# A change to a kernel

A Trainium2 kernel in raw Bass. Each change is traced through the code before it is run; then its result is given, and at the end why.

## The inputs

The reference program's inputs, by name, type and shape:

~~~text
L0_attn_z: float32 [4, 512, 128]
L0_attn_Wqkv: float32 [128, 384]
L0_attn_Wout: float32 [128, 128]
L0_ffn_centroids: float32 [8, 128]
L0_ffn_Wp: float32 [128, 128]
L0_ffn_bp: float32 [128]
L0_ffn_W1: float32 [8, 128, 512]
L0_ffn_b1: float32 [8, 512]
L0_ffn_W2: float32 [8, 512, 128]
L0_ffn_b2: float32 [8, 128]
L1_attn_Wq: float32 [128, 128]
L1_attn_bq: float32 [128]
L1_attn_Wk: float32 [128, 8]
L1_attn_bk: float32 [8]
L1_attn_Wv: float32 [128, 8]
L1_attn_bv: float32 [8]
L1_attn_Wo: float32 [128, 128]
L1_attn_bo: float32 [128]
L1_ffn_w_gate: float32 [352, 128]
L1_ffn_w_up: float32 [352, 128]
L1_ffn_w_down: float32 [128, 352]
~~~

## The kernel

This version passes the check below. Parts that the changes do not touch are left out, as marked.

~~~python
from contextlib import ExitStack
import concourse.bass as bass
import numpy as np
from concourse import mybir
F32 = mybir.dt.float32
BF16 = mybir.dt.bfloat16
I32 = mybir.dt.int32
ALU = mybir.AluOpType
ACT = mybir.ActivationFunctionType
AX = mybir.AxisListType
P = 128
B, T, D = 4, 512, 128
NB = T // P
NT = B * NB
H, DK = 16, 8
HG = 4
G = H // HG
VW = 32
E, F, FC = 8, 512, 4
I = 352
# ... lines 21 to 24 left out
KR = 96
# ... lines 26 to 29 left out
S_BANK = (0, 1)
ST_BANK = (2, 4)
O_BANK = 6
M_BANK = 7
S_UNITS = [(0, (0, 1, 2, 3)), (1, (0, 1)), (1, (2, 3))] + [(2, (j,)) for j in range(HG)] + [
    (3, (j,)) for j in range(HG)]
NS = len(S_UNITS)
KB_AT = {0: (0, 512), 1: (512, 384), 3: (896, 128), 2: (1024, 256)}
PW = 1280
NV = HG + 1
# ... lines 40 to 46 stand in the diff
        o = []
# ... lines 48 to 68 stand in the diff
                ahead = ahead[:1] + [("LOADB", 0, g - 2)] * (g >= 2)
            o += [(n, b, k, 0) for n, b, k in ahead if b < B]
        steps.append(o)
    return first, steps
ROUTING = [("LN", "NORM"), ("XT",), ("XH", "SQ"), ("DOT", "ROUTE"), (), (), ("CT",), ("BB",)]
def experts_order(b):
    o = []
    for e in range(E):
        for f in range(FC):
            o.append(("H", b, e, f))
            if b or e:
                o.append(("Y", b - (e == 0), (e - 1) % E, f))
        if b + 1 < B:
            o += [(n, b + 1, 0, 0) for n in ROUTING[e] if n != "BB"]
        if e == 0 and b:
            o.append(("BB", b, 0, 0))
# ... lines 85 to 104 stand in the diff
def network_order():
    def of(stage, steps):
        return [(stage, *step) for step in steps]
    def upto(steps, mark):
        at = steps.index(mark)
        return steps[:at], steps[at:]
    (first0, steps0), (first1, steps1) = attention_order(0), attention_order(1)
# ... lines 112 to 119 stand in the diff
    head, experts[0] = experts[0][:4 * FC], experts[0][4 * FC:]
    head[FC:FC] = of("M", [("CT", 0, 0, 0), ("BB", 0, 0, 0)])
# ... lines 122 to 135 stand in the diff
    with ctx:
        def sb(name, shape, dt=F32):
            return ctx.enter_context(nc.sbuf_tensor(name, shape, dt))
        def sem(name):
            return ctx.enter_context(nc.semaphore(name))
        ps = ctx.enter_context(nc.psum_tensor("ps", [P, 8, 512], F32))
        misc = ps[:, M_BANK, :]
        x = sb("x", [P, NT, D])
        xn = sb("xn", [P, NB, D])
# ... lines 145 to 150 left out
        ident = sb("ident", [P, P])
# ... lines 152 to 155 left out
        wqkv_sb = sb("wqkv_sb", [P, 3 * D])
        wq1 = sb("wq1", [P, D])
        wkv1 = sb("wkv1", [P, 2, DK])
        wqp = [sb(f"wqp{n}", [P, D]) for n in range(2)]
        wqs = sb("wqs", [P, D])
        wkp = sb("wkp", [P, D])
        wkr = sb("wkr", [P, SR])
        wks = sb("wks", [P, SR])
        wo_sb = [sb(f"wo_sb{n}", [P, D]) for n in range(2)]
# ... lines 165 to 167 left out
        bob = sb("bob", [P, D])
# ... lines 169 to 175 left out
        stA = sb("stA", [KR, 2, 2 * HG, T], BF16)
# ... lines 177 to 190 left out
        w1_sb = sb("w1_sb", [P, E, F])
        w2_sb = sb("w2_sb", [P, E, FC, D])
# ... lines 193 to 215 left out
        wdT = sb("wdT", [P, 3, D])
# ... lines 217 to 221 left out
        hq = w1f[:, 6 * I:(6 + NB) * I].rearrange("p (t c) -> p t c", t=NB)
# ... lines 223 to 226 left out
        hqT = vraw[:].rearrange("p s t c -> p s (t c)")[:, :, 0:3 * P].rearrange("p s (r c) -> p s r c", r=3)
        dst = nc.dram_tensor("stack_scratch", [B, 2, TERMS, D, T], BF16).ap()
        dmx = nc.dram_tensor("max_scratch", [B, G, 3, HG, T], BF16).ap()
        ld_e = sem("ld_e")
        ld_f = sem("ld_f")
        ld_we = sem("ld_we")
        setup = {n: sem(n) for n in ("su_rows", "su_scale", "su_root", "su_cp", "su_bank", "su_took", "su_wq", "su_rdy")}
        M = {n: sem(n + "_m") for n in "xnT xh xhT sq dot roots1 roots2 r_a r_b comb ct combT bb bbd h ge y acc".split()}
        R = {n: sem(n + "_r") for n in "xs xq hb hg xnT gu si hh hq ht hqT dn done".split()}
        ld_x = [sem(f"ld_x{b}") for b in range(B)]
        ld_fill = sem("ld_fill")
        cleared_a = sem("cleared_a")
        cleared_b = sem("cleared_b")
        ld_w0 = sem("ld_w0")
        ld_w1 = sem("ld_w1")
        made = sem("made")
        made_w = sem("made_w")
# ... lines 244 to 248 left out
        def link(eng, ins):
            which, s = ("dve", dve_seq) if eng is nc.vector else ("pool", pool_seq)
# ... lines 251 to 253 left out
        N = {n: sem(n) for n in ("stat", "norm", "rstd", "xt")}
        both = ("xnT q k v qhi khi qrest krest qmid kmid split vraw va store "
                "sc maxd mt negm mpart mstore st ex pv oTs ot on ont onTs wo xdone").split()
        rotary = "qs ks qf kf qsum ksum kacc kparts rotq rotk".split()
        A = []
        for layer in range(2):
            a = {n: sem(f"{n}_{layer}") for n in both + rotary * layer}
            for n in ("loadA", "loadB", "mload"):
                a[n] = [sem(f"{n}{g}_{layer}") for g in range(G)]
            A.append(a)
        STORES = (6, 3)
        NLA = (2, 1)
        def attention_sync(sp, layer, name, b, g, u):
# ... lines 267 to 278 stand in the diff
            elif name in ("LOADA", "LOADB"):
                st, ld, used, per = (stA, "loadA", "sc", NS) if name == "LOADA" else (stB, "loadB", "st", NV)
                ws = slice((g % 2) * HG, (g % 2 + 1) * HG)
                if name == "LOADA" and i == 0 and layer == 0:
                    sp.wait_ge(cleared_a, 1)
# ... lines 284 to 287 left out
                elif layer:
                    sp.wait_ge(A[0][used], (B * G - 1 + i) * per)
                for c in range(NLA[layer]):
                    sp.dma_start(st[0:SR, c, ws, :],
                                 dst[b, c].rearrange("g (d h) t -> (g d) h t", h=H)[:, hs, :]).then_inc(a[ld][g], 16)
# ... lines 293 to 295 left out
            elif name == "MT":
                sp.wait_ge(a["negm"], i + 1)
                sp.dma_start(dmx[b, g].rearrange("c h t -> (c h) t"), mrow[:]).then_inc(a["mstore"], 16)
        def attention_tensor(pe, take, layer, name, b, g, u):
            a = A[layer]
            i = b * G + g
            if name == "S":
                qb, heads = S_UNITS[u]
                n = i * NS + u
                if u == 0:
                    pe.wait_ge(cleared_a, 1)
# ... lines 307 to 312 left out
                bank = S_BANK[n % 2]
# ... lines 314 to 321 left out
            elif name == "ST":
                n = i * NV + u
                if u == 0:
                    pe.wait_ge(a["loadB"][g], 16 * NLA[layer] * (b + 1))
                    pe.wait_ge(a["mload"][g], 16 * (b + 1))
                    pe.wait_ge(ld_fill, 16)
# ... lines 328 to 338 left out
                if u < HG:
                    pe.matmul(ps[:, base, 0:P], identb[:], mask_kq[:], start=False, stop=True)
                    last = pe.matmul(ps[:, base + 1, :].rearrange("p (a c) -> p a c", a=NB)[:, 0:4:3, :], identb[:],
                                     mask_kq[:].unsqueeze(1).broadcast_to([P, 2, P]), start=False, stop=True)
                else:
                    for c in range(2):
                        last = pe.matmul(ps[:, base + c, :].rearrange("p (h k) -> p h k", h=2)[:, :, 0:P], identb[:],
                                         mask_kq[:].unsqueeze(1).broadcast_to([P, 2, P]), start=False, stop=True)
                last.then_inc(a["st"], 1)
            elif name == "PV":
                pe.wait_ge(a["ex"], (i + 1) * NV)
                if i == 0 and layer == 0:
                    pe.wait_ge(made, MADE)
                pe.wait_ge(a["va"], b + 1)
                if i:
                    pe.wait_ge(a["oTs"], i)
                for kb in range(NB):
                    off, w = KB_AT[kb]
                    for j in range(HG):
                        last = pe.matmul(ps[VW * j:VW * (j + 1), O_BANK, kb * P:T],
# ... lines 359 to 361 left out
            elif name == "MT":
                pe.wait_ge(a["mpart"], i + 1)
                take(a["negm"], i + 1)
# ... lines 365 to 368 left out
            elif name == "XT":
                pe.wait_ge(N["norm"], 2 * B * layer + b + 1)
                take(a["xnT"], b + 1)
                for t in range(NB):
                    last = pe.transpose(misc[:, t * P:(t + 1) * P], xn[:, t, :], ident[:])
# ... lines 374 to 380 stand in the diff
                w = {("Q", 0): wqp[0], ("Q", 1): wqp[1], ("QS", 1): wqs, ("K", 0): wkp, ("K", 1): wkr,
                     ("KS", 1): wks}[name, layer]
                m = w.shape[1]
                pe.matmul(misc[0:m, :], w[:], xnT[:], start=True, stop=True).then_inc(a[name.lower()], 1)
            elif name == "V":
                take(a["vraw"], b + 1)
                w = wqkv_sb[:, 2 * D:3 * D] if layer == 0 else wkv1[:, 1, :]
                m = D if layer == 0 else DK
# ... lines 389 to 391 left out
            elif name == "OT":
                pe.wait_ge(a["oTs"], i + 1)
                take(a["on"], i + 1)
                for t in range(NB):
                    last = pe.transpose(misc[:, t * P:(t + 1) * P], oT[:, t * P:(t + 1) * P], ident[:])
                last.then_inc(a["ot"], 1)
            elif name == "ONT":
                pe.wait_ge(a["on"], (b + 1) * G)
                take(a["onTs"], b + 1)
                for t in range(NB):
                    last = pe.transpose(misc[:, t * P:(t + 1) * P], on[:, t, :], ident[:])
                last.then_inc(a["ont"], 1)
            elif name == "WO":
                pe.wait_ge(a["onTs"], b + 1)
                take(a["xdone"], b + 1)
# ... lines 407 to 410 left out
        def attention_scalar(act, layer, name, b, g, u):
            a = A[layer]
            i = b * G + g
            if name == "ST":
                n = i * NV + u
# ... lines 416 to 427 left out
            elif name == "MT":
# ... lines 429 to 431 left out
                elif layer:
                    act.wait_ge(A[0]["mstore"], 16 * B * G)
                act.activation(mrow[:], misc[0:3 * HG, :], ACT.Copy).then_inc(a["negm"], 1)
            elif name == "XT":
                act.wait_ge(N["xt"], 2 * B * layer + b + 1)
                if b:
                    act.wait_ge(a["v"], b)
                act.activation(xnT[:], misc[:], ACT.Copy).then_inc(a["xnT"], 1)
            elif name in ("Q", "K") and layer == 0:
# ... lines 441 to 443 left out
                act.activation(part[:, "QK".index(name), 0, :], misc[:], ACT.Copy).then_inc(a[name.lower() + "hi"], 1)
            elif name in ("QH", "KH"):
                c, m = "QK".index(name[0]), (P, SR)[name == "KH"]
                act.wait_ge(a[name[0].lower() + "sum"], b + 1)
# ... lines 448 to 451 left out
                elif layer:
                    act.wait_ge(A[0]["store"], 16 * STORES[0] * B)
                act.activation(part[0:m, c, 0, :], q32[0:m, 2 * c, :], ACT.Copy).then_inc(a[name[0].lower() + "hi"], 1)
            elif name in ("QM", "KM"):
                c, m = "QK".index(name[0]), (P, SR)[layer and name == "KM"]
                act.wait_ge(a[name[0].lower() + "rest"], b + 1)
                act.activation(part[0:m, c, 1, :], rest_of(layer, c)[0:m], ACT.Copy).then_inc(a[name[0].lower() + "mid"], 1)
            elif name == "V" and layer == 0:
# ... lines 460 to 462 left out
                act.activation(vraw[:, b % 2].rearrange("p n d -> p (n d)"), misc[:], ACT.Copy).then_inc(a["vraw"], 1)
            elif name == "PV":
# ... lines 465 to 467 left out
                act.activation(oT[:], ps[:, O_BANK, :], ACT.Copy).then_inc(a["oTs"], 1)
            elif name == "ONT":
# ... lines 470 to 472 left out
                act.activation(onT[:], misc[:], ACT.Copy).then_inc(a["onTs"], 1)
        def rest_of(layer, c):
            return q32[:, (c, 2 * c + 1)[layer], :]
        def attention_vector(dve, layer, name, b, g, u):
# ... lines 477 to 479 left out
            if name in ("Q", "K") and layer == 0:
                c = "QK".index(name)
                if b:
                    dve.wait_ge(a["split"], 2 * b)
                dve.wait_ge(a[name.lower() + "hi"], b + 1)
                nc.vector.tensor_tensor(rest_of(0, c), misc, part[:, c, 0, :], ALU.subtract).then_inc(a[name.lower() + "rest"], 1)
# ... lines 486 to 493 left out
            elif name == "Q" and layer:
                dve.wait_ge(a["q"], b + 1)
                if b:
                    dve.wait_ge(a["split"], b)
# ... lines 498 to 507 left out
            elif name == "V" and layer:
# ... lines 509 to 511 left out
                nc.vector.tensor_tensor(vraw[:, b % 2, :, 0:DK], misc[:, 0:NB * DK].rearrange("p (t c) -> p t c", t=NB),
                                        bvb[:].unsqueeze(1).broadcast_to([P, NB, DK]), ALU.add).then_inc(a["vraw"], 1)
# ... lines 514 to 517 left out
                nc.vector.scalar_tensor_tensor(kA[0:SR, b, :], part[0:SR, 1, 2, :], pick_sb[:, 2:3],
                                               kA[0:SR, b, :], ALU.mult, ALU.add).then_inc(a["kacc"], 1)
            elif name == "S":
# ... lines 521 to 531 left out
                if u == NS - 1:
                    dve.wait_ge(a["maxd"], (i + 1) * NS)
# ... lines 534 to 553 left out
            elif name == "WO":
                dve.wait_ge(a["wo"], b + 1)
                if layer:
                    link(nc.vector, nc.vector.tensor_tensor(xs, xs, bob[:].unsqueeze(1).broadcast_to([P, NB, D]), ALU.add))
                nc.vector.tensor_tensor(xs, misc.rearrange("p (t c) -> p t c", t=NB), xs,
                                        ALU.add).then_inc(a["xdone"], 1)
        def attention_gpsimd(pool, layer, name, b, g, u):
            a = A[layer]
            i = b * G + g
            if name == "LN":
                norm_gpsimd(pool, 2 * B * layer + b)
            elif name in ("QM", "KM") and layer == 0:
                c = "QK".index(name[0])
                pool.wait_ge(a[name[0].lower() + "mid"], b + 1)
                nc.gpsimd.tensor_tensor(part[:, c, 2, :], rest_of(0, c), part[:, c, 1, :], ALU.subtract).then_inc(a["split"], 1)
            elif name in ("QS", "KS"):
                c, m = "QK".index(name[0]), (P, SR)[name == "KS"]
# ... lines 571 to 573 left out
                nc.gpsimd.tensor_tensor(whole, whole, other, ALU.add).then_inc(a[name[0].lower() + "sum"], 1)
            elif name in ("QH", "KH"):
                c, m = "QK".index(name[0]), (P, SR)[name == "KH"]
                pool.wait_ge(a[name[0].lower() + "hi"], b + 1)
                nc.gpsimd.tensor_tensor(rest_of(1, c)[0:m], q32[0:m, 2 * c, :], part[0:m, c, 0, :],
                                        ALU.subtract).then_inc(a[name[0].lower() + "rest"], 1)
            elif name in ("QM", "KM"):
                c, m = "QK".index(name[0]), (P, SR)[name == "KM"]
                pool.wait_ge(a[name[0].lower() + "mid"], b + 1)
                nc.gpsimd.tensor_tensor(part[0:m, c, 2, :], rest_of(1, c)[0:m], part[0:m, c, 1, :],
                                        ALU.subtract).then_inc(a["kparts" if c else "split"], 1)
            elif name == "VA":
                pool.wait_ge(a["vraw"], b + 1)
                if b:
                    pool.wait_ge(a["pv"], b * G)
                if layer == 0:
# ... lines 590 to 601 stand in the diff
                pe.wait_ge(setup["su_rows"], 1)
                pe.wait_ge(made_w, 3)
                take(setup["su_took"], 1)
                for k, (row, n) in enumerate(((0, P), (2, P), (3, P), (5, SR), (6, SR))):
                    last = pe.matmul(misc[0:n, k:k + 1], rows[0:1, row, 0:n], ones[0:1, 0:1], start=True, stop=True)
                last.then_inc(bank, 1)
            elif name == "B1":
                pe.wait_ge(ld_e, 16 * 4)
                take(setup["su_took"], 2)
                pe.transpose(misc[:, 0:E * FC], b1n[:], ident[0:E * FC, 0:E * FC]).then_inc(bank, 1)
            elif name == "CENTT":
                take(setup["su_took"], 3)
                pe.wait_ge(setup["su_cp"], 1)
                pe.transpose(misc[:, 0:E], csq[:], ident[0:E, 0:E]).then_inc(bank, 1)
            elif name == "CNORM":
                take(setup["su_took"], 4)
                pe.matmul(misc[:, 0:E], ones[:], cpT2[:], start=True, stop=True).then_inc(bank, 1)
            elif name == "TW":
                pe.wait_ge(setup["su_wq"], c + 1)
                take(setup["su_took"], 5 + c)
                for r in range(3):
                    m = min(P, I - r * P)
                    if c < 2:
                        last = pe.transpose(misc[:, r * P:r * P + m], w_in[0:m, c, r, :], ident[0:m, 0:m])
                    else:
                        last = pe.transpose(misc[0:m, r * P:(r + 1) * P], w_dn[:, r * P:r * P + m], ident[:])
                last.then_inc(bank, 1)
# ... lines 629 to 640 left out
        def on_grid(eng, n, tmp):
            y, m = (tmp[:, k, 0:n] for k in range(2))
            link(eng, eng.tensor_tensor(y, y, m, ALU.add))
            return eng.tensor_tensor(y, y, m, ALU.subtract)
        def scaled(eng, n, out_, sc, tmp):
            return eng.tensor_tensor(out_.rearrange("p (k c) -> p k c", c=BLK),
                                     tmp[:, 0, 0:n].rearrange("p (k c) -> p k c", c=BLK),
                                     sc.unsqueeze(2).broadcast_to([P, n // BLK, BLK]), ALU.mult)
# ... lines 649 to 655 stand in the diff
                dve.wait_ge(bank, 1)
                v.tensor_copy(cols[:, 0:3], misc[:, 0:3])
                v.tensor_copy(cols[0:SR, 3:5], misc[0:SR, 3:5]).then_inc(took, 1)
            elif name == "B1":
                dve.wait_ge(bank, 2)
                v.tensor_copy(b1c[:], misc[:, 0:E * FC]).then_inc(took, 1)
            elif name == "CENT":
                dve.wait_ge(ld_e, 16 * 4)
# ... lines 664 to 670 left out
            elif name == "CENTT":
                dve.wait_ge(bank, 3)
                link(v, v.tensor_copy(cpT[:], misc[:, 0:E]))
                v.tensor_tensor(cpT2[:], cpT[:], cpT[:], ALU.mult).then_inc(took, 1)
            elif name == "CNORM":
                dve.wait_ge(bank, 4)
                link(v, v.tensor_scalar(cn[:, 0, :], misc[:, 0:E], CLIP, None, ALU.min))
                v.tensor_scalar(cn[:, 1, :], cn[:, 0, :], -1.0, 1.0, ALU.mult, ALU.add).then_inc(took, 1)
            elif name == "QW":
# ... lines 680 to 682 left out
                if c == 0:
                    dve.wait_ge(ld_f, 16 * 5)
                    dve.wait_ge(A[0]["pv"], B * G)
# ... lines 686 to 690 left out
            elif name == "TW":
                dve.wait_ge(bank, 5 + c)
                if c < 2:
                    v.tensor_copy(wguT[:, c, :], misc[:, 0:I]).then_inc(took, 1)
                else:
                    v.tensor_copy(wdT[:, 0:2, :].rearrange("p r n -> p (r n)"), misc[:, 0:2 * P])
                    v.tensor_copy(wdT[0:I - 2 * P, 2, :], misc[0:I - 2 * P, 2 * P:3 * P]).then_inc(took, 1)
        def setup_rows_vector(dve):
            v = nc.vector
            dve.wait_ge(ld_w1, 16 * 12)
# ... lines 701 to 718 left out
        def setup_gpsimd(pool, name):
            if name == "CLEAR":
                nc.gpsimd.memset(stB[:].rearrange("p c h t -> p (c h t)"), 0.0).then_inc(cleared_b, 1)
                nc.gpsimd.memset(vA[:].rearrange("p n h c -> p (n h c)"), 0.0).then_inc(made, 1)
                pool.wait_ge(made, 8)
                nc.gpsimd.memset(vA[:, :, :, DK], 1.0).then_inc(made, 1)
                nc.gpsimd.memset(kA[:], 1.0).then_inc(made, 1)
                nc.gpsimd.iota(order8[:], pattern=[[-1, E]], base=E, channel_multiplier=0,
                               allow_small_or_imprecise_dtypes=True).then_inc(made, 1)
                pool.wait_ge(made, MADE)
# ... lines 729 to 732 left out
        def norm_vector(dve, n, name, b, ready):
            xs = x[:, b * NB:(b + 1) * NB, :]
            if name == "LN":
                dve.wait_ge(*ready)
                if n:
                    dve.wait_ge(N["norm"], n)
# ... lines 739 to 744 left out
            else:
                dve.wait_ge(N["rstd"], n + 1)
                if n:
                    dve.wait_ge(N["xt"], n)
# ... lines 749 to 751 left out
                ins.then_inc(N["norm"], 1)
        def norm_gpsimd(pool, n):
            pool.wait_ge(N["stat"], n + 1)
            link(nc.gpsimd, nc.gpsimd.tensor_scalar(veps[:], mv[:, :, 1], EPS_LN, None, ALU.add))
            nc.gpsimd.tensor_tensor(rstd[:], veps[:], half[:, 0:NB], ALU.pow).then_inc(N["rstd"], 1)
        def experts_tensor(pe, take, name, b, e, f):
            if name == "XT":
                pe.wait_ge(N["norm"], B + b + 1)
                take(M["xnT"], b + 1)
                for t in range(NB):
                    last = pe.transpose(misc[:, t * P:(t + 1) * P], xn[:, t, :], ident[:])
                last.then_inc(N["xt"], 1)
            elif name == "XH":
                pe.wait_ge(M["xnT"], b + 1)
                take(M["xhT"], b + 1)
                pe.matmul(misc, wp_sb[:], xmT[:, b % 2, :], start=True, stop=True).then_inc(M["xh"], 1)
            elif name == "DOT":
                pe.wait_ge(M["sq"], b + 1)
                take(M["r_a"], b + 1)
# ... lines 771 to 775 left out
            elif name == "CT":
                pe.wait_ge(M["comb"], b + 1)
                take(M["combT"], b + 1)
                for t in range(NB):
                    last = pe.transpose(misc[0:E, t * P:(t + 1) * P], comb[:, b % 2, t, :], ident[:])
                last.then_inc(M["ct"], 1)
            elif name == "BB":
                pe.wait_ge(M["combT"], b + 1)
                take(M["bbd"], b + 1)
                for t in range(NB):
                    last = pe.matmul(misc[:, t * P:(t + 1) * P], combT[:, t * P:(t + 1) * P], b2_sb[:], start=True, stop=True)
                last.then_inc(M["bb"], 1)
# ... lines 788 to 794 stand in the diff
                pe.matmul(ps[:, ST_BANK[0] + n % 2, :], w1_sb[:, e, f * P:(f + 1) * P], xmT[:, b % 2, :],
                          start=True, stop=True).then_inc(M["h"], 1)
            elif name == "Y":
                m = b * E + e
                if f == 0:
# ... lines 800 to 802 left out
                for c in range(FC):
                    last = pe.matmul(ps[:, ST_BANK[1] + m % 2, f * P:(f + 1) * P], hT[:, (m % 2) * FC + c, f * P:(f + 1) * P],
                                     w2_sb[:, e, c, :], start=(c == 0), stop=(c == FC - 1))
                if f == NB - 1:
                    last.then_inc(M["y"], 1)
        def experts_scalar(act, name, b, e, f):
            if name == "XT":
                act.wait_ge(N["xt"], B + b + 1)
                if b >= 2:
                    act.wait_ge(M["h"], (b - 1) * E * FC)
                act.activation(xmT[:, b % 2, :], misc, ACT.Copy).then_inc(M["xnT"], 1)
            elif name == "XH":
# ... lines 815 to 817 left out
                else:
                    act.wait_ge(setup["su_took"], 2)
                    act.wait_ge(A[0]["split"], 2 * B)
                act.activation(xhT, misc, ACT.Identity, bias=cols[:, 0:1]).then_inc(M["xhT"], 1)
            elif name == "CT":
# ... lines 823 to 825 left out
                act.activation(combT, misc[0:E, :], ACT.Copy).then_inc(M["combT"], 1)
            elif name == "H":
# ... lines 828 to 832 left out
                if n == 0:
                    act.wait_ge(A[0]["pv"], B * G - 1)
                act.activation(hT[:, (m % 2) * FC + f, :], ps[:, ST_BANK[0] + n % 2, :], ACT.Gelu,
                               bias=b1c[:, e * FC + f:e * FC + f + 1]).then_inc(M["ge"], 1)
        def experts_vector(dve, name, b, e, f):
# ... lines 838 to 846 left out
            elif name == "BB":
                dve.wait_ge(M["bb"], b + 1)
                xs = x[:, b * NB:(b + 1) * NB, :]
                v.tensor_tensor(xs, misc.rearrange("p (t c) -> p t c", t=NB), xs, ALU.add).then_inc(M["bbd"], 1)
            elif name == "Y" and f == NB - 1:
# ... lines 852 to 856 left out
                for t in range(NB):
                    xt = x[:, b * NB + t, :]
# ... lines 859 to 861 left out
        def route_vector(dve, b):
# ... lines 863 to 883 left out
            link(v, v.tensor_scalar(b8, b8, EPS_BALL, None, ALU.add))
            link(v, v.reciprocal(c8, b8))
            link(v, v.tensor_tensor(a8, a8, c8, ALU.mult))
            link(v, v.tensor_scalar(a8, a8, 2.0, 1.0, ALU.mult, ALU.add))
            link(v, v.tensor_scalar(a8, a8, 1.0 + EPS_BALL, None, ALU.max))
            for k, oh in enumerate((oh1, oh2)):
# ... lines 890 to 895 left out
                if k == 0:
                    link(v, v.scalar_tensor_tensor(a8, oh, 1e30, a8, ALU.mult, ALU.add))
            link(v, v.tensor_scalar(two[:, 1], two[:, 0], -1.0, None, ALU.add))
            v.scalar_tensor_tensor(two[:, 2], two[:, 0], 1.0, two[:, 1], ALU.add, ALU.mult).then_inc(M["r_b"], 1)
            dve.wait_ge(M["roots2"], b + 1)
            link(v, v.tensor_tensor(two[:, 0], two[:, 0], two[:, 3], ALU.add))
            link(v, v.tensor_tensor(s_, two[:, 0, :, 0], two[:, 0, :, 1], ALU.add))
# ... lines 903 to 908 left out
            v.tensor_tensor(comb[:, b % 2], oh1, oh2, ALU.add).then_inc(M["comb"], 1)
        def experts_gpsimd(pool, name, b, e, f):
            g_ = nc.gpsimd
            if name == "LN":
                norm_gpsimd(pool, B + b)
            elif name == "SQ":
                pool.wait_ge(M["xhT"], b + 1)
                g_.tensor_tensor(sq, xhT, xhT, ALU.mult).then_inc(M["sq"], 1)
            elif name == "ROUTE":
                pool.wait_ge(M["r_b"], 2 * b + 1)
# ... lines 919 to 927 stand in the diff
                pe.wait_ge(R["xq"], b + 1)
                take(R["xnT"], b + 1)
                for k in range(NB):
                    last = pe.transpose(misc[:, k * P:(k + 1) * P], xn[:, k, :], ident[:])
                last.then_inc(N["xt"], 1)
            elif name == "GU":
                if t == 0:
                    pe.wait_ge(R["xnT"], b + 1)
                if n == 0:
                    pe.wait_ge(A[1]["maxd"], B * G * NS)
                elif n < LONE:
                    pe.wait_ge(R["hh"], n)
                elif n == LONE:
                    pe.wait_ge(R["hh"], n)
                    pe.wait_ge(A[1]["ex"], B * G * NV)
                else:
                    pe.wait_ge(R["hh"], n - 1)
                for c in range(2):
                    last = pe.matmul(ps[:, gu_bank(n) + c, 0:I], xqT[:, b % 2, t * P:(t + 1) * P], wguT[:, c, :],
                                     start=True, stop=True)
# ... lines 948 to 966 stand in the diff
            n = b * NB + t
            if name == "XT":
                act.wait_ge(N["xt"], 3 * B + b + 1)
                if b >= 2:
                    act.wait_ge(R["gu"], (b - 1) * NB)
                act.activation(xqT[:, b % 2, :], misc, ACT.Copy).then_inc(R["xnT"], 1)
            elif name == "GU":
                act.wait_ge(R["gu"], n + 1)
                if n >= 2:
                    act.wait_ge(R["hh"], n - 1)
                act.activation(gs[:, n % 2, :], ps[:, gu_bank(n), 0:I], ACT.Silu).then_inc(R["si"], 1)
            elif name == "HT":
                act.wait_ge(R["ht"], n + 1)
                if n >= 2:
# ... lines 981 to 988 stand in the diff
            if name in ("LN", "NORM"):
                norm_vector(dve, 3 * B + b, name, b, (A[1]["xdone"], b + 1))
            elif name == "QX":
                dve.wait_ge(N["norm"], 3 * B + b + 1)
                if b:
                    dve.wait_ge(R["xq"], b)
                sc, inv = (qs[:, 0, k, 0:T // BLK] for k in range(2))
# ... lines 996 to 1002 stand in the diff
                v.tensor_tensor(hh[:, (n // 2) % 2, n % 2, :], ps[:, gu_bank(n) + 1, 0:I], gs[:, n % 2, :], ALU.mult).then_inc(R["hh"], 1)
            elif name == "QH":
                m = b * 2 + t
                dve.wait_ge(R["hh"], 2 * m + 2)
                if m >= 2:
                    dve.wait_ge(R["hq"], m - 1)
                hv = hh[:, m % 2].rearrange("p t c -> p (t c)")
                sc, inv = (qs[:, 1 + m % 2, k, 0:2 * I // BLK] for k in range(2))
                link(v, block_scales(hv, 2 * I, sc, inv))
                binades(hv, 2 * I, inv, tmp_h[:, m % 2]).then_inc(R["hb"], 1)
            elif name == "QO":
                m = b * 2 + t
                dve.wait_ge(R["hg"], m + 1)
                if b:
# ... lines 1017 to 1027 stand in the diff
            elif name == "QH":
                m = b * 2 + t
                pool.wait_ge(R["hb"], m + 1)
                on_grid(nc.gpsimd, 2 * I, tmp_h[:, m % 2]).then_inc(R["hg"], 1)
            elif name == "QX":
                pool.wait_ge(R["xs"], b + 1)
# ... lines 1034 to 1039 left out
        def _(sp):
            xv = z.rearrange("b (n p) d -> p b n d", p=P)
            sp.dma_start(x[:, 0:NB, :], xv[:, 0]).then_inc(ld_x[0], 16)
            sp.dma_start(wqkv_sb[:], wqkv).then_inc(ld_w0, 16)
            sp.dma_start(wo_sb[0][:], wout).then_inc(ld_w0, 16)
            for b in range(1, B):
                sp.dma_start(x[:, b * NB:(b + 1) * NB, :], xv[:, b]).then_inc(ld_x[b], 16)
            sp.dma_start(wq1[:], wq).then_inc(ld_w1, 16)
            sp.dma_start(wkv1[:, 0, :], wk).then_inc(ld_w1, 16)
            sp.dma_start(wkv1[:, 1, :], wv).then_inc(ld_w1, 16)
            sp.dma_start(wo_sb[1][:], wo).then_inc(ld_w1, 16)
            sp.dma_start(rq[:], rope_q.rearrange("c p t -> p c t")).then_inc(ld_w1, 16)
            sp.dma_start(rk[:], rope_k.rearrange("c p t -> p c t")).then_inc(ld_w1, 16)
            sp.dma_start(pick_sb[:], pick).then_inc(ld_w1, 16)
            sp.dma_start(rows[0:1, 0, :], bp.rearrange("(o d) -> o d", o=1)).then_inc(ld_w1, 16)
            sp.dma_start(rows[0:1, 1, :], bq.rearrange("(o d) -> o d", o=1)).then_inc(ld_w1, 16)
            sp.dma_start(rows[0:1, 4, 0:DK], bk.rearrange("(o d) -> o d", o=1)).then_inc(ld_w1, 16)
            sp.dma_start(bvb[:], bv.partition_broadcast(P)).then_inc(ld_w1, 16)
            sp.dma_start(bob[:], bo.partition_broadcast(P)).then_inc(ld_w1, 16)
            sp.dma_start(b1n[:], b1.rearrange("e (c p) -> (e c) p", p=P)).then_inc(ld_e, 16)
            sp.dma_start(b2_sb[:], b2).then_inc(ld_e, 16)
            sp.dma_start(wp_sb[:], wp).then_inc(ld_e, 16)
            sp.dma_start(cent_sb[:], cent).then_inc(ld_e, 16)
            sp.wait_ge(made, 7)
            for c, w in ((0, wg), (1, wu)):
                sp.dma_start(w_in[:, c, 0:2, :], w[0:2 * P, :].rearrange("(r p) k -> p r k", p=P)).then_inc(ld_f, 16)
                sp.dma_start(w_in[0:I - 2 * P, c, 2, :], w[2 * P:I, :]).then_inc(ld_f, 16)
            sp.dma_start(w_dn[:], wd).then_inc(ld_f, 16)
            for stage, *step in order:
# ... lines 1069 to 1081 stand in the diff
            pe.wait_ge(made, 3)
            free = [None]
            def take(s, value):
                if free[0]:
                    pe.wait_ge(*free[0])
                free[0] = (s, value)
            for stage, *step in order:
                if stage in ("A0", "A1"):
                    attention_tensor(pe, take, int(stage[1]), *step)
                elif stage == "SETUP":
                    setup_tensor(pe, take, *step[:2])
                elif stage == "M":
                    experts_tensor(pe, take, *step)
                else:
                    fp4_tensor(pe, take, *step)
        @block.scalar
        def _(act):
            for stage, *step in order:
                if stage in ("A0", "A1"):
                    attention_scalar(act, int(stage[1]), *step)
                elif stage == "M":
                    experts_scalar(act, *step)
                elif stage == "F":
# ... lines 1105 to 1114 stand in the diff
                    attention_vector(dve, int(stage[1]), *step)
                elif stage == "SETUP":
                    setup_vector(dve, *step[:2])
                elif stage == "M":
                    experts_vector(dve, *step)
                elif stage == "F":
                    fp4_vector(dve, *step)
        @block.gpsimd
        def _(pool):
            link(nc.gpsimd, nc.gpsimd.memset(ident[:], 0.0))
            link(nc.gpsimd, nc.gpsimd.affine_select(ident[:], ident[:], compare_op=ALU.not_equal, fill=1.0, base=0,
                                                    pattern=[[-1, P]], channel_multiplier=1))
            nc.gpsimd.tensor_copy(identb[:], ident[:]).then_inc(made, 1)
            for m, step, mul in ((mask_qk, -1, 1), (mask_kq, 1, -1)):
                link(nc.gpsimd, nc.gpsimd.memset(m[:], 0.0))
                nc.gpsimd.affine_select(m[:], m[:], compare_op=ALU.is_ge, fill=NEG, base=0,
                                        pattern=[[step, P]], channel_multiplier=mul).then_inc(made, 1)
            nc.gpsimd.memset(half[:], -0.5).then_inc(made, 1)
            nc.gpsimd.memset(phalf[:], 0.5).then_inc(made, 1)
            nc.gpsimd.memset(w_in[:, :, 2, :], 0.0).then_inc(made, 1)
            nc.gpsimd.memset(fill[:], 1.0).then_inc(made, 1)
            pool.wait_ge(made, 7)
            for stage, *step in order:
                if stage in ("A0", "A1"):
                    attention_gpsimd(pool, int(stage[1]), *step)
                elif stage == "SETUP":
                    setup_gpsimd(pool, step[0])
                elif stage == "M":
                    experts_gpsimd(pool, *step)
                elif stage == "F":
                    fp4_gpsimd(pool, *step)
# ... lines 1146 to 1161 left out
def kernel(**inputs):
# ... lines 1163 to 1168 left out
    for name, a in given:
        arrays[f"in_{name}_dram"] = a
        args.append(nc.dram_tensor(f"in_{name}_dram", a.shape, _mybir.dt.from_np(a.dtype), kind="ExternalInput").ap())
    args.append(nc.dram_tensor("out_0_dram", (B, T, D), F32, kind="ExternalOutput").ap())
# ... lines 1173 to 1175 left out
~~~

## The check

Each version is built for the chip and then run in the instruction-level simulator with its race detector on. The run must end, and the outputs must be finite and agree with the reference within bounds. A version can fail by a data race, a semaphore race, a deadlock, NaN or inf, wrong values, a read of memory that it has not written, or a refusal by the build. The simulator fills memory that was never written with NaN and refuses most reads of bytes that still belong to an earlier tile.

## Change 1, to the kernel above

~~~diff
--- before.py
+++ after.py
@@ -40,7 +40,7 @@
 def attention_order(layer):
     first = [("LN", 0, 0, 0), ("NORM", 0, 0, 0), ("XT", 0, 0, 0), ("Q", 0, 0, 0)]
     first += [("QS", 0, 0, 0), ("QH", 0, 0, 0)] * layer + [("K", 0, 0, 0), ("QM", 0, 0, 0)]
-    first += [("KS", 0, 0, 0), ("KH", 0, 0, 0)] * layer + [("KM", 0, 0, 0), ("SPLIT", 0, 0, 0)]
+    first += [("KS", 0, 0, 0), ("KH", 0, 0, 0)] * layer + [("KM", 0, 0, 0), ("SPLITQ", 0, 0, 0), ("SPLITK", 0, 0, 0)]
     first += [("V", 0, 0, 0), ("LN", 1, 0, 0), ("NORM", 1, 0, 0)] + [("LOADA", 0, g, 0) for g in range(2)]
     steps = []
     for s in range(B + 2):
@@ -48,21 +48,22 @@
         for g in range(G):
             turned = [("QS", s + 1, 0), ("QH", s + 1, 0)] * layer, [("KS", s + 1, 0), ("KH", s + 1, 0)] * layer
             misc = {
-                0: [[("MT", s - 1, 3)], [("PV", s - 2, 3), ("VA", s - 1, 0)], [("XT", s + 1, 0)],
+                0: [[], [("MT", s - 1, 3), ("PV", s - 2, 3), ("VA", s - 1, 0)], [("XT", s + 1, 0)],
                     [("OT", s - 2, 3)], [("Q", s + 1, 0)], turned[0]],
-                1: [[("MT", s, 0)], [("PV", s - 1, 0)], [("K", s + 1, 0), ("QM", s + 1, 0)], [("ONT", s - 2, 0)],
+                1: [[], [("MT", s, 0), ("PV", s - 1, 0)], [("K", s + 1, 0), ("QM", s + 1, 0)], [("ONT", s - 2, 0)],
                     turned[1], [("OT", s - 1, 0), ("KM", s + 1, 0)]],
-                2: [[("MT", s, 1)], [("PV", s - 1, 1), ("SPLIT", s + 1, 0)], [("WO", s - 2, 0)], [("LN", s + 2, 0)],
+                2: [[], [("MT", s, 1), ("PV", s - 1, 1), ("SPLITQ", s + 1, 0), ("SPLITK", s + 1, 0)], [("WO", s - 2, 0)], [("LN", s + 2, 0)],
                     [("OT", s - 1, 1)], []],
-                3: [[("MT", s, 2)], [("PV", s - 1, 2)], [("V", s + 1, 0)], [("NORM", s + 2, 0)],
+                3: [[], [("MT", s, 2), ("PV", s - 1, 2)], [("V", s + 1, 0)], [("NORM", s + 2, 0)],
                     [("OT", s - 1, 2)], []],
             }[g]
             for v in range(NV + 1):
-                for u in ((2 * v, 2 * v + 1) if v < NV else (NS - 1,)):
-                    if s < B:
-                        o.append(("S", s, g, u))
+                if s < B:
+                    o.append(("S", s, g, 2 * v))
                 if v < NV and 1 <= s <= B:
                     o.append(("ST", s - 1, g, v))
+                if v < NV and s < B:
+                    o.append(("S", s, g, 2 * v + 1))
                 o += [(n, b, k, 0) for n, b, k in misc[v] if 0 <= b < B]
             ahead = [("LOADA", s + (g + 2) // G, (g + 2) % G), ("LOADB", s - 1 + (g + 2) // G, (g + 2) % G)]
             if s == 0:
@@ -85,20 +86,37 @@
     if b == B - 1:
         o += [("Y", B - 1, E - 1, t) for t in range(NB)]
     return o
-def fp4_rest(b, m):
-    return [("QO", b, m, 0), ("HT", b, 2 * m, 0), ("HT", b, 2 * m + 1, 0), ("DN", b, m, 0)]
-def fp4_order(b):
-    o = []
-    for m in range(NB // 2):
-        o += [("GU", b, 2 * m, 0), ("GU", b, 2 * m + 1, 0)]
-        if m == 0 and b + 1 < B:
-            o += [(n, b + 1, 0, 0) for n in ("LN", "NORM", "QX")]
-        o.append(("QH", b, m, 0))
-        if m and b + 1 < B:
+LONE = 6
+def fp4_order():
+    pairs = NB // 2
+    def hidden(m):
+        b, t = m // pairs, 2 * (m % pairs)
+        if 2 * m < LONE:
+            return [("GU", b, t, 0), ("HH", b, t, 0), ("GU", b, t + 1, 0), ("HH", b, t + 1, 0)], []
+        return [("GU", b, t, 0), ("GU", b, t + 1, 0)], [("HH", b, t, 0), ("HH", b, t + 1, 0)]
+    def rest(m):
+        b, k = m // pairs, m % pairs
+        return [("HT", b, 2 * k, 0), ("HT", b, 2 * k + 1, 0), ("DN", b, k, 0)]
+    o = [("XT", 0, 0, 0), ("LN", 1, 0, 0)] + hidden(0)[0]
+    for m in range(B * pairs):
+        b, k = m // pairs, m % pairs
+        if k == pairs - 1 and b + 1 < B:
             o.append(("XT", b + 1, 0, 0))
-        if m or b:
-            o += fp4_rest(*((b, m - 1) if m else (b - 1, NB // 2 - 1)))
-    return o
+        made, read = hidden(m + 1) if m + 1 < B * pairs else ([], [])
+        if k == 0 and b + 1 < B:
+            o += [(n, b + 1, 0, 0) for n in ("NORM", "QX")]
+        o += made + [("QH", b, k, 0)]
+        if m:
+            o.append(("QO", (m - 1) // pairs, (m - 1) % pairs, 0))
+        o += read
+        if m > 1:
+            o.append(("DA", (m - 2) // pairs, (m - 2) % pairs, 0))
+        if m:
+            o += rest(m - 1)
+        if k == pairs - 1 and b + 2 < B:
+            o.append(("LN", b + 2, 0, 0))
+    m = B * pairs - 1
+    return o + [("QO", m // pairs, m % pairs, 0)] + rest(m) + [("DA", n // pairs, n % pairs, 0) for n in (m - 1, m)]
 def merged(one, two):
     at = [((i + 0.5) / len(one), 0, i) for i in range(len(one))] + [((i + 0.5) / len(two), 1, i) for i in range(len(two))]
     return [(one, two)[w][i] for _, w, i in sorted(at)]
@@ -112,8 +130,8 @@
     small = [("SETUP", n, 0, 0, 0) for n in ("ROWS", "COLS", "CENT", "B1", "CENTP", "CENTT", "CNORM")]
     weights = [("SETUP", n, c, 0, 0) for c in range(3) for n in ("QW", "TW")]
     o = of("A0", first0[:1]) + [("SETUP", "CLEAR", 0, 0, 0)] + of("A0", first0[1:]) + [("SETUP", "LOAD", 0, 0, 0)]
-    o += merged(of("A0", steps0[0]), small)
-    for s in range(1, B):
+    o += small + of("A0", steps0[0]) + merged(of("A0", steps0[1]), [("SETUP", "LOADE", e, 0, 0) for e in range(E)])
+    for s in range(2, B):
         o += of("A0", steps0[s])
     o += merged(of("A0", steps0[B]), of("M", [(n, 0, 0, 0) for ns in ROUTING[:-2] for n in ns]))
     experts = [of("M", experts_order(b)) for b in range(B)]
@@ -122,14 +140,14 @@
     tail = of("A0", steps0[B + 1])
     o += tail[:1] + merged(head, tail[1:]) + experts[0] + merged(experts[1], weights)
     plain, beside = upto(experts[2], ("M", "H", 2, 5, 0))
+    plain, norm = upto(plain, ("M", "H", 2, 2, 0))
     more, last = upto(experts[3], ("M", "H", 3, 1, 0))
-    o += plain + merged(beside + more, of("A1", first1)) + merged(last, of("A1", steps1[0]))
-    for s in range(1, B):
+    o += plain + merged(norm, of("A1", first1[:2])) + merged(beside + more, of("A1", first1[2:])) + merged(last, of("A1", steps1[0]))
+    for s in range(1, B - 1):
         o += of("A1", steps1[s])
-    fp4 = of("F", [(n, 0, 0, 0) for n in ("LN", "NORM", "QX", "XT")] + sum((fp4_order(b) for b in range(B)), []))
-    beside, rest = upto(fp4, ("F", "GU", 1, 2, 0))
-    o += merged(of("A1", steps1[B] + steps1[B + 1]), beside) + rest
-    return o + of("F", fp4_rest(B - 1, NB // 2 - 1))
+    o += merged(of("A1", steps1[B - 1]), of("F", [(n, 0, 0, 0) for n in ("LN", "NORM", "QX")]))
+    beside, rest = upto(of("F", fp4_order()), ("F", "GU", LONE // NB, LONE % NB, 0))
+    return o + merged(of("A1", steps1[B] + steps1[B + 1]), beside) + rest
 def network(nc, z, wqkv, wout, cent, wp, bp, w1, b1, w2, b2, wq, bq, wk, bk, wv, bv, wo, bo,
             wg, wu, wd, rope_q, rope_k, pick, out):
     ctx = ExitStack()
@@ -267,12 +285,14 @@
             a = A[layer]
             i = b * G + g
             hs = slice(g * HG, (g + 1) * HG)
-            if name == "SPLIT":
-                sp.wait_ge(a["split"], (b + 1) * (2 - layer))
+            if name == "SPLITQ":
+                sp.wait_ge(a["split"], b + 1 if layer else 2 * b + 1)
                 sp.dma_start(dst[b, 0, 0:3].rearrange("g p t -> p g t"), part[:, 0, 0:3, :]).then_inc(a["store"], 16)
                 sp.dma_start(dst[b, 0, 3:5].rearrange("g p t -> p g t"), part[:, 0, 0:2, :]).then_inc(a["store"], 16)
                 sp.dma_start(dst[b, 0, 5], part[:, 0, 0, :]).then_inc(a["store"], 16)
+            elif name == "SPLITK":
                 if layer == 0:
+                    sp.wait_ge(a["split"], 2 * b + 2)
                     for g0, g1, w in ((0, 3, 0), (3, 5, 1), (5, 6, 2)):
                         sp.dma_start(dst[b, 1, g0:g1].rearrange("g p t -> p g t"),
                                      part[:, 1, w:w + 1, :].broadcast_to([P, g1 - g0, T])).then_inc(a["store"], 16)
@@ -374,7 +394,7 @@
                 last.then_inc(N["xt"], 1)
             elif name in ("Q", "QS", "K", "KS"):
                 if b == 0 and layer == 0:
-                    pe.wait_ge(made_w, 2)
+                    pe.wait_ge(made_w, 3)
                 pe.wait_ge(a["xnT"], b + 1)
                 done = {"Q": ("qrest", "qf")[layer], "K": ("krest", "kf")[layer], "QS": "rotq", "KS": "rotk"}[name]
                 take(a[done], b + 1)
@@ -590,12 +610,13 @@
                     nc.gpsimd.tensor_copy(vA[:, :, :, 0:DK], vraw[:, b % 2].rearrange("p n (h c) -> p n h c", h=H)).then_inc(a["va"], 1)
                 else:
                     nc.gpsimd.tensor_copy(vA[:, :, 0, 0:DK], vraw[:, b % 2, :, 0:DK]).then_inc(a["va"], 1)
-        def setup_sync(sp, name):
+        def setup_sync(sp, name, c):
             if name == "LOAD":
                 sp.wait_ge(cleared_b, 1)
                 sp.dma_start(stB[MR:MR + 3, 1], fill[:].unsqueeze(1).broadcast_to([3, 2 * HG, T])).then_inc(ld_fill, 16)
-                sp.dma_start(w1_sb[:], w1.rearrange("e d f -> d e f")).then_inc(ld_we, 16)
-                sp.dma_start(w2_sb[:], w2.rearrange("e (c p) n -> p e c n", p=P)).then_inc(ld_we, 16)
+            elif name == "LOADE":
+                sp.dma_start(w1_sb[:, c, :], w1[c]).then_inc(ld_we, 16)
+                sp.dma_start(w2_sb[:, c], w2[c].rearrange("(c p) n -> p c n", p=P)).then_inc(ld_we, 16)
         def setup_tensor(pe, take, name, c):
             bank = setup["su_bank"]
             if name == "COLS":
@@ -649,7 +670,10 @@
         def setup_vector(dve, name, c):
             v, took, bank = nc.vector, setup["su_took"], setup["su_bank"]
             if name == "CLEAR":
-                v.memset(stA[:].rearrange("p c h t -> p (c h t)"), 0.0).then_inc(cleared_a, 1)
+                dve.wait_ge(ld_w0, 32)
+                for n, w in ((0, wqp[0]), (1, wkp)):
+                    v.tensor_copy(w[:].rearrange("p (d h) -> p d h", h=H),
+                                  wqkv_sb[:, n * D:(n + 1) * D].rearrange("p (h d) -> p d h", h=H)).then_inc(made_w, 1)
             elif name == "ROWS":
                 setup_rows_vector(dve)
             elif name == "COLS":
@@ -788,7 +812,7 @@
             elif name == "H":
                 n = (b * E + e) * FC + f
                 if n == 0:
-                    pe.wait_ge(ld_we, 16 * 2)
+                    pe.wait_ge(ld_we, 16 * 2 * E)
                     pe.wait_ge(A[0]["ex"], B * G * NV)
                 if n >= 2:
                     pe.wait_ge(M["ge"], n - 1)
@@ -919,9 +943,10 @@
                 g_.tensor_tensor(r1[:, 1, :], r1[:, 0, :], half[:, 0:NB], ALU.pow).then_inc(M["roots1"], 1)
                 pool.wait_ge(M["r_b"], 2 * b + 2)
                 g_.tensor_tensor(two[:, 3], two[:, 2], phalf[:].rearrange("p (t k) -> p t k", t=NB), ALU.pow).then_inc(M["roots2"], 1)
-        LONE = 6
         def gu_bank(n):
             return 0 if n <= LONE else 2 * (n % 2)
+        def turn_bank(n):
+            return ps[:, O_BANK, :] if n % 2 and n > 1 else misc
         def fp4_tensor(pe, take, name, b, t, u):
             n = b * NB + t
             if name == "XT":
@@ -948,19 +973,25 @@
                 last.then_inc(R["gu"], 1)
             elif name == "HT":
                 pe.wait_ge(R["hq"], n // 2 + 1)
-                take(R["hqT"], n + 1)
+                if turn_bank(n) is misc:
+                    take(R["hqT"], n + 1)
+                elif n >= 5:
+                    pe.wait_ge(R["hqT"], n - 1)
+                else:
+                    pe.wait_ge(A[1]["oTs"], B * G)
                 for r in range(3):
                     m = min(P, I - r * P)
-                    last = pe.transpose(misc[0:m, r * P:(r + 1) * P], hq[:, t, r * P:r * P + m], ident[:])
+                    last = pe.transpose(turn_bank(n)[0:m, r * P:(r + 1) * P], hq[:, t, r * P:r * P + m], ident[:])
                 last.then_inc(R["ht"], 1)
             elif name == "DN":
                 m = b * (NB // 2) + t
-                pe.wait_ge(R["hqT"], 2 * m + 2)
-                take(R["done"], m + 1)
+                if m:
+                    pe.wait_ge(R["done"], m)
                 for k in range(2):
+                    pe.wait_ge(R["hqT"], 2 * m + k + 1)
                     for r in range(3):
                         w = min(P, I - r * P)
-                        last = pe.matmul(misc[:, k * P:(k + 1) * P], hqT[0:w, k, r, :], wdT[0:w, r, :],
+                        last = pe.matmul(ps[:, k, I:I + P], hqT[0:w, k, r, :], wdT[0:w, r, :],
                                          start=(r == 0), stop=(r == 2))
                 last.then_inc(R["dn"], 1)
         def fp4_scalar(act, name, b, t, u):
@@ -981,8 +1012,9 @@
                     act.wait_ge(R["dn"], n // 2)
                 elif n == 0:
                     act.wait_ge(A[1]["va"], B)
-                act.activation(hqT[:, n % 2, 0:2, :].rearrange("p r c -> p (r c)"), misc[:, 0:2 * P], ACT.Copy)
-                act.activation(hqT[0:I - 2 * P, n % 2, 2, :], misc[0:I - 2 * P, 2 * P:3 * P], ACT.Copy).then_inc(R["hqT"], 1)
+                bank = turn_bank(n)
+                act.activation(hqT[:, n % 2, 0:2, :].rearrange("p r c -> p (r c)"), bank[:, 0:2 * P], ACT.Copy)
+                act.activation(hqT[0:I - 2 * P, n % 2, 2, :], bank[0:I - 2 * P, 2 * P:3 * P], ACT.Copy).then_inc(R["hqT"], 1)
         def fp4_vector(dve, name, b, t, u):
             v = nc.vector
             n = b * NB + t
@@ -996,7 +1028,7 @@
                 xf = xn[:].rearrange("p t d -> p (t d)")
                 link(v, block_scales(xf, T, sc, inv))
                 binades(xf, T, inv, tmp_x).then_inc(R["xs"], 1)
-            elif name == "GU":
+            elif name == "HH":
                 dve.wait_ge(R["si"], n + 1)
                 if n >= 4:
                     dve.wait_ge(R["hb"], n // 2 - 1)
@@ -1017,11 +1049,11 @@
                     dve.wait_ge(R["ht"], (b - 1) * NB + 2 * t + 2)
                 scaled(v, 2 * I, hq[:, 2 * t:2 * t + 2, :].rearrange("p t c -> p (t c)"), qs[:, 1 + m % 2, 0, 0:2 * I // BLK],
                        tmp_h[:, m % 2]).then_inc(R["hq"], 1)
-            elif name == "DN":
+            elif name == "DA":
                 m = b * 2 + t
                 dve.wait_ge(R["dn"], m + 1)
                 xt = x[:, 2 * m:2 * m + 2, :]
-                v.tensor_tensor(xt, misc[:, 0:2 * P].rearrange("p (t c) -> p t c", t=2), xt, ALU.add).then_inc(R["done"], 1)
+                v.tensor_tensor(xt, ps[:, 0:2, I:I + P], xt, ALU.add).then_inc(R["done"], 1)
         def fp4_gpsimd(pool, name, b, t, u):
             if name == "LN":
                 norm_gpsimd(pool, 3 * B + b)
@@ -1069,13 +1101,13 @@
                 if stage in ("A0", "A1"):
                     attention_sync(sp, int(stage[1]), *step)
                 elif stage == "SETUP":
-                    setup_sync(sp, step[0])
+                    setup_sync(sp, *step[:2])
             ov = out.rearrange("b (n p) d -> p b n d", p=P)
             for b in range(B):
                 sp.wait_ge(R["done"], (b + 1) * (NB // 2))
                 sp.dma_start(ov[:, b], x[:, b * NB:(b + 1) * NB, :]).then_inc(out_done, 16)
             sp.wait_ge(out_done, 16 * B)
-            for loads, n in ((ld_w0, 2), (ld_w1, 12), (ld_f, 5), (ld_e, 4), (ld_we, 2), (ld_fill, 1)):
+            for loads, n in ((ld_w0, 2), (ld_w1, 12), (ld_f, 5), (ld_e, 4), (ld_we, 2 * E), (ld_fill, 1)):
                 sp.wait_ge(loads, 16 * n)
         @block.tensor
         def _(pe):
@@ -1105,10 +1137,7 @@
                     fp4_scalar(act, *step)
         @block.vector
         def _(dve):
-            dve.wait_ge(ld_w0, 32)
-            for n, w in ((0, wqp[0]), (1, wkp)):
-                nc.vector.tensor_copy(w[:].rearrange("p (d h) -> p d h", h=H),
-                                      wqkv_sb[:, n * D:(n + 1) * D].rearrange("p (h d) -> p d h", h=H)).then_inc(made_w, 1)
+            nc.vector.memset(stA[:].rearrange("p c h t -> p (c h t)"), 0.0).then_inc(cleared_a, 1)
             nc.vector.memset(ones[:], 1.0).then_inc(made_w, 1)
             for stage, *step in order:
                 if stage in ("A0", "A1"):
~~~

### Trace

1. Hunks, in order.
- `attention_order`: SPLIT becomes SPLITQ and SPLITK; MT moves from slot 0 to slot 1 with PV; ST v falls between S 2v and S 2v+1.
- `fp4_order`: one list for all batches; GU split into GU and HH, DN into DN and DA; LONE becomes global.
- `network_order`: `small` runs before step 0; LOADE goes beside step 1; layer-1 LN/NORM and F LN/NORM/QX move earlier.
- `attention_sync`: two split waits on `split`.
- Q/K wait `made_w` 3; LOADE loads per expert; CLEAR and the block start swap work; H waits `16 * 2 * E`.
- `turn_bank`: odd HT from HT3 on goes to O_BANK; DN writes banks 0 and 1, columns 352 to 479; DA reads them.
- SP passes two arguments; final drain counts `2 * E`.

2. S/ST loop. NV=5 and NS=11. v=0 gives S0, ST0, S1; v=4 gives S8, ST4, S9; v=5 gives S10. All eleven S and five ST appear once, in rising order. `misc[v]` has six lists for v=0..5. Closed.

3. Does MT in slot 1 come too late for its reader? MT(s,0) stands in step s, g=1. LOADB(s,0) is appended at the end of g=2. MT(s-1,3) stands at g=0, and LOADB(s-1,3) ends g=1. Each is still after its MT. `pe.wait_ge(a["mpart"], i + 1)` needs S10 of the previous group, already earlier in the order. The tail's first entry must be PV: at s=5, MT(4,3) is filtered and PV(3,3) is first, so `tail[:1]` keeps its meaning.

4. SPLITQ, layer 0: `split` is raised by Pool for QM then KM of every batch. The order has QM before KM at each batch, so 2b+1 means QM(b), and SPLITK's 2b+2 means KM(b). Can KM's increment stand for QM's? Both are on one Pool queue; per the GPSIMD page of the Trainium skill, an instruction completes when all eight cores have finished, and each core finishes N before starting N+1. Layer 1 waits b+1, since its K part increments `kparts`. Three stores each keep the total at 6 and 3.

5. Start of DVE: `memset(stA)` raises `cleared_a`, `ones` raises `made_w` to 1, then LN 0, then CLEAR's two copies raise it to 3. PE's Q waits 3, so both `wqp[0]` and `wkp` are written. The copies wait `ld_w0` 32, so V's direct read of `wqkv_sb` is ordered behind Q on PE. COLS also waits 3, as before. Pool's CLEAR branch is untouched.

6. `small` earlier: `su_took` values run COLS 1, B1 2, CENTT 3, CNORM 4, in list order. ROWS waits `ld_w1` 192, issued by SP before the order loop. The rest of ROWS is left out. Printed PE accesses to `misc` go through `take`.

7. LOADE: `w1[c]` is [128,512] into `w1_sb[:, c, :]`; `w2[c]` becomes [128,4,128] into `w2_sb[:, c]`. Sixteen DMAs raise `ld_we` to 256; H waits 256 before the first read, and Y follows on PE. The drain's count agrees. `*step[:2]` supplies name and e.

8. Early layer-1 LN/NORM. `norm` starts at H(2,2,0), after the M-stage XT(3) placed at e=1. NORM n=8 waits `xt` 8, which is that transpose. So `xn` is free and no forward wait arises.

9. Early F LN/NORM/QX beside layer-1 step 3. LN 12 waits `xdone` 1; WO(0) is in step 2. NORM 12 waits `xt` 12; XT(3) is in step 2. The aliases of `tmp_x` are left out; the `xt` 12 wait does place QX behind every expert matmul queued on PE before that XT.

10. FP4 order. Start: XT0, LN1, GU0, HH0, GU1, HH1. m=0: NORM1, QX1, GU2/HH2, GU3/HH3, QH0. m=1: XT1, GU4/HH4, GU5/HH5, QH1, QO0, HT0, HT1, DN0, LN2. m=2: NORM2, QX2, GU6, GU7, QH2, QO1, HH6, HH7, DA0, HT2, HT3, DN1. m=7: QH7, QO6, DA5, HT12, HT13, DN6; then QO7, HT14, HT15, DN7, DA6, DA7. LN2 needs `xdone` 3: it sits at about 0.90 of the merge, WO(2) at about 0.62. The producers checked precede their waits, save DN7, step 13.

11. Does DN0, with no `done` wait, meet readers of banks 0 and 1? HT0 waits `hq` 1, from QO0, which follows HH5 on DVE; HH5 waits `si` 6. So the ACT read of bank 0 and DVE read of bank 1 are over. S readers ended before GU0 (`maxd`).

12. Does GU6 destroy DN0's result before DA0? GU6 writes columns 0 to 351 of banks 0 and 1, and DN's sums stand at 352 to 479. The PSUM page of the Trainium skill says a `first_mm` matmul clears bits over the bank, not data. DN's three-matmul groups are contiguous on PE, so no clear falls inside one. Bytes survive.

13. Can DA collide with PE? For m=2, DA0 follows HH6 and HH7 on DVE, so GU6 has completed; GU7 is in banks 2 and 3. The next PE write to bank 0 is DN1, which waits `done` 1. For m=6: GU14 (bank 0), GU15 (bank 2), HH14, HH15, DA4, and DN5 waits `done` 5. The same wait puts DN behind ACT's GU read, through `si` and HH. GU8 follows DN1 on PE and waits `hh` 7. At the end DN7 waits `done` 7 from DA6, whose `dn` 7 comes from DN6: a forward entry in the list, but no cycle.

14. O_BANK. HT3 waits `oTs` 16, so every PV copy is done. HT5 waits `hqT` 4, after HT3's ACT read; HT15 waits 14. HT4 takes misc and waits `(hqT, 3)` from HT2. `hqT` slots: HT4 waits `dn` 2, so DN1 has read slot 0. DN's per-k wait 2m+k+1 matches HT order.

15. Other reuse. QH2 waits `hq` 1 before `tmp_h` slot 0 returns; QO0 is in m=1. HH4 waits `hb` 1. ACT GU7 waits `hh` 6 for `gs` slot 1; GU9 waits 8, with HH7 already queued. DA's operands are [128,2,128] on both sides, one PSUM input; `x` tiles 2m and 2m+1 match. `done` reaches 8 and SP waits 2, 4, 6, 8.

16. No fault follows from the printed lines. The riskiest new access is DA's late read of banks shared with GU; `pe.wait_ge(R["done"], m)` and HH before DA close it. Residual doubt lies in left-out aliases touched by the earlier QX and `small`. The forecast is a pass.

Verdict before the run: it passes the check (chance of passing: 79 in 100).

### Result

The version passed the check.

## Why change 1 passed

A near version deadlocked:

~~~text
DeadlockException: Deadlock detected!
simulate(): machine quiescent with 23 timeline(s) still parked — deadlock:
  core 0 I-440: parked on SemWait { wait: SyncWait { sync_type: semaphore, id: 141, ant_name: Some("done_r"), wait_mode: sem_ge_imm, wait_value: Some(2), wait_reg: None }, receive_overhead_ns: 0 }
  core 0 I-4995: parked on SemWait { wait: SyncWait { sync_type: semaphore, id: 232, ant_name: Some("xdone_1"), wait_mode: sem_ge_imm, wait_value: Some(3), wait_reg: None }, receive_overhead_ns: 29 }
[cut]
~~~

From that version to this one (the hunks that bear on the fault; 3 others are left out):

~~~diff
--- before.py
+++ after.py
@@ -97,20 +97,25 @@
     def rest(m):
         b, k = m // pairs, m % pairs
-        return [("QO", b, k, 0), ("HT", b, 2 * k, 0), ("HT", b, 2 * k + 1, 0), ("DN", b, k, 0)]
+        return [("HT", b, 2 * k, 0), ("HT", b, 2 * k + 1, 0), ("DN", b, k, 0)]
     o = [("XT", 0, 0, 0), ("LN", 1, 0, 0)] + hidden(0)[0]
     for m in range(B * pairs):
         b, k = m // pairs, m % pairs
         if k == pairs - 1 and b + 1 < B:
-            o += [("XT", b + 1, 0, 0)] + [("LN", b + 2, 0, 0)] * (b + 2 < B)
+            o.append(("XT", b + 1, 0, 0))
         made, read = hidden(m + 1) if m + 1 < B * pairs else ([], [])
-        o += made + [("QH", b, k, 0)] + read
+        if k == 0 and b + 1 < B:
+            o += [(n, b + 1, 0, 0) for n in ("NORM", "QX")]
+        o += made + [("QH", b, k, 0)]
+        if m:
+            o.append(("QO", (m - 1) // pairs, (m - 1) % pairs, 0))
+        o += read
         if m > 1:
             o.append(("DA", (m - 2) // pairs, (m - 2) % pairs, 0))
-        if k == 0 and b + 1 < B:
-            o += [(n, b + 1, 0, 0) for n in ("NORM", "QX")]
         if m:
             o += rest(m - 1)
+        if k == pairs - 1 and b + 2 < B:
+            o.append(("LN", b + 2, 0, 0))
     m = B * pairs - 1
-    return o + rest(m) + [("DA", n // pairs, n % pairs, 0) for n in (m - 1, m)]
+    return o + [("QO", m // pairs, m % pairs, 0)] + rest(m) + [("DA", n // pairs, n % pairs, 0) for n in (m - 1, m)]
 def merged(one, two):
     at = [((i + 0.5) / len(one), 0, i) for i in range(len(one))] + [((i + 0.5) / len(two), 1, i) for i in range(len(two))]
~~~

The easiest break was the place of `("LN", 2, 0, 0)` in the merged layer-1 and FP4 list. On the vector engine, `norm_vector` waits `(A[1]["xdone"], b + 1)`, that is 3. That value comes from WO of batch 2, later or earlier in the same queue. An in-order queue whose wait needs its own later instruction stops for ever; this rule rests on the code's single `order` list and the in-order queue that the Trainium skill states for VectorE.

`merged` sorts by `(i + 0.5) / len`. The attention part has 38 entries and WO(2) is at index 23: 23.5/38 = 0.618. In this version LN(2) is at index 23 of 26: 0.904, after WO(2).

The near version appended it with XT: `[("LN", b + 2, 0, 0)] * (b + 2 < B)`. There it is at index 14 of 24: 0.604, just before WO(2). The message fits: I-4995 waits `xdone_1` at 3. I-440, likely the output DMA's wait on `done_r` at 2, follows because no DA can run: all of them stand after LN(2) in the vector queue. The lines that keep it right are `if k == pairs - 1 and b + 2 < B:` and the append under it, after `rest(m - 1)`.

On a chip. No chip run of this version is shown, and a pass in the simulator leaves that open.

The trace in hindsight. The forecast was right. Step 10 decided it: it set LN2 at about 0.90 against WO(2) at about 0.62, and both recount as 0.904 and 0.618. Step 16 named DA as the riskiest access; its ordering by `done` and HH holds too.

Step 14 is false at "HT4 takes misc and waits `(hqT, 3)` from HT2". XT2 stands between them at m=3 and itself takes misc, so XT2 waits `hqT` 3 and HT4 waits `xnT` 3. The bank stays protected.

The pass settles, for the simulator, the doubt in steps 6, 9 and 16 about left-out rows and aliases.

To carry over. When a proportional merge places entries of two lists on one in-order engine queue, recompute the fractions for each entry whose wait is met by the other list, because moving an entry or changing a list's length can put the wait ahead of its own producer.
